# A change to a kernel

A Trainium2 kernel in raw Bass. Each change is traced through the code before it is run; then its result is given, and at the end why.

## The inputs

From the reference program:

~~~python
kernel_name = 'mk_seq_preln_d2_jaxref_r8_7530a3'
~~~

The reference program's inputs, by name, type and shape:

~~~text
L0_attn_h: float32 [4, 1024, 128]
L0_attn_Wqvk: float32 [128, 384]
L0_attn_Wo: float32 [128, 128]
L0_ffn_router_w: float32 [128, 8]
L0_ffn_gate_proj: float32 [8, 128, 352]
L0_ffn_up_proj: float32 [8, 128, 352]
L0_ffn_down_proj: float32 [8, 352, 128]
L1_attn_w_q: float32 [128, 128]
L1_attn_w_k: float32 [128, 32]
L1_attn_w_v: float32 [128, 32]
L1_attn_w_o: float32 [128, 128]
L1_attn_g: float32 [128]
L1_ffn_W1: float32 [128, 512]
L1_ffn_b1: float32 [512]
L1_ffn_quantum_phases: float32 [512]
L1_ffn_quantum_weights_real: float32 [512]
L1_ffn_quantum_weights_imag: float32 [512]
L1_ffn_W2: float32 [512, 128]
L1_ffn_b2: float32 [128]
~~~

## The kernel

This version passes the check below. Parts that the changes do not touch are left out, as marked.

~~~python
from contextlib import ExitStack
import numpy as np
# ... lines 3 to 8 stand in the diff
AX = mybir.AxisListType.X
P = 128
B, S, D = 4, 1024, 128
H, HD, KV = 16, 8, 4
T = B * S // P
GT = 4
NG = T // GT
GW = GT * P
# ... lines 17 to 19 left out
FC = F1 // P
LN_EPS = 1e-5
RMS_EPS = float(np.finfo(np.float32).eps)
# ... lines 23 to 31 stand in the diff
TWO_PI = 2.0 * np.pi
C1 = 6.28125
# ... lines 34 to 40 stand in the diff
        self.eng, self.sem, self.start, self.n, self.own_wait = eng, sem, 0, 0, own_wait
    def done(self, ins):
        self.n += 1
        ins.then_inc(self.sem, 1)
        self.eng.wait_ge(self.sem, self.start + self.n)
        if self.own_wait:
            self.eng.nop(nofuse=True)
    def loop(self, turn, each):
        self.first = self.start + self.n
        self.start, self.n = self.first + turn * each, 0
# ... lines 51 to 53 left out
class Heads:
    def __init__(self, causal, letters):
        self.causal = causal
# ... lines 57 to 66 left out
    def keys(self, i):
        return P * (i + 1) if self.causal else S
    def order(self, letters):
        out, count, borrowed = [], dict.fromkeys("abpmsctn", 0), []
        for at, letter in enumerate(letters):
# ... lines 72 to 87 left out
            else:
                kind = {"n": "ON", "s": "MC"}[letter]
# ... lines 90 to 97 left out
EARLY = {
    "tensor": [{1: (0, 0), 3: (0, 1), 6: (0, 2), 8: (0, 3)}, {1: (0, 0), 3: (0, 1), 6: (0, 2), 7: (1, 0), 9: (1, 1)}],
    "vector": [{0: (0, 0), 3: (0, 1), 5: (0, 2), 8: (0, 3)}, {0: (0, 0), 3: (0, 1), 5: (0, 2), 6: (1, 0), 9: (1, 1), 11: (1, 2)}],
# ... lines 101 to 114 stand in the diff
        def sem(name):
            return ctx.enter_context(nc.semaphore(name))
# ... lines 117 to 143 stand in the diff
        wg = sb("wg", [P, E, F0])
        wu = sb("wu", [P, E, F0])
        wd = sb("wd", [P, len(FCH), E, D])
        wq1 = sb("wq1", [P, D])
        wk1 = sb("wk1", [P, KV * HD])
        wv1 = sb("wv1", [P, KV * HD])
# ... lines 150 to 173 left out
        tokens = sb("tokens", [P, GT, D])
        tokens2 = sb("tokens2", [P, GT, D])
# ... lines 176 to 184 stand in the diff
        rb = sb("rb", [P, GT, E])
        rc = sb("rc", [P, GT, E])
# ... lines 187 to 195 left out
        cos_th = sb("cos_th", [P, FC])
        coef = sb("coef", [P, FC])
# ... lines 198 to 203 stand in the diff
            return 2 * (unit % 2)
# ... lines 205 to 218 stand in the diff
            s[l]["parts_written"] = [sem(f"parts_written{l}_{half}") for half in range(2)]
        loaded = [[sem(f"loaded{l}_{k}") for k in range(SLOTS)] for l in range(2)]
        pre = {n: sem("pre_" + n) for n in
               ("attn_staged", "a_turned", "a_ready", "wo_out", "stats", "rstd", "normed", "turned", "h_ready",
                "logits", "shifted", "exped", "ranked", "weights")}
        moe = {n: sem("moe_" + n) for n in ("gate", "up", "silu", "mul", "down", "acc")}
        ff = {n: sem("ff_" + n) for n in
              ("attn_staged", "a_turned", "a_ready", "wo_out", "added", "stats", "rstd", "normed", "turned", "h_ready",
               "hidden", "arg", "hid", "turns", "reduced", "sine", "mixed", "relu", "y_out", "y_ready", "stored")}
        theta = {n: sem("theta_" + n) for n in ("reduced", "sines")}
# ... lines 229 to 235 left out
            (b2r[:, :], b2.rearrange("(a d) -> a d", a=1).broadcast_to([P, D])), (ropeT[:, :], rope),
        ]
# ... lines 238 to 245 stand in the diff
        def _(sp):
            for b in range(B):
                tiles = slice(b * BT, (b + 1) * BT)
                sp.dma_start(x[:, tiles, :], x_dram[:, tiles, :]).then_inc(x_in[b], 16)
            for semaphore in starting:
                sp.sem_inc(semaphore, 1)
            sp.sem_inc(ff["y_out"], FC)
# ... lines 253 to 274 stand in the diff
                for q in range(2):
                    load(0, q)
                sp.wait_ge(sl["v_taken"], NG + AT_ONE)
                for half in range(2):
                    sp.wait_ge(sl["parts_written"][half], 32 * (NG // 2))
                load(0, 2)
                negmax_rows(0, 0)
                def batch(b, final):
                    for q in range(4):
                        g = 4 * b + q
                        if q == 0 or not final:
                            sp.wait_ge(sl["o_turned"], 2 * g + AT_ONE)
                            load(b if q == 0 else b + 1, (q + 3) % 4)
                        if q < 3 or not final:
                            negmax_rows((q + 1) % 4, g + 1)
                with sp.Fori(0, B - 1) as b:
                    batch(b, False)
                batch(B - 1, True)
            with sp.Fori(0, NG) as u:
                sp.wait_ge(ff["y_ready"], u + 1 + AT_ONE)
                sp.dma_start(out_dram[:, bass.ts(u, GT), :], y[:, :, :]).then_inc(ff["stored"], 16)
            sp.wait_ge(ff["stored"], 16 * NG + AT_ONE)
        @block.gpsimd
# ... lines 298 to 317 stand in the diff
                apart(pool)
                own.done(pool.tensor_scalar(rtmp[:, :], mv[:, :, 1], LN_EPS, 1.0, ALU.add, ALU.mult))
                pool.tensor_tensor(rstd[:, :], rtmp[:, :], power[:, :], ALU.pow).then_inc(done, 1)
            def inverse_of_batches():
                for b in range(B):
                    pool.wait_ge(s[0]["stats_ready"], b + 1)
                    apart(pool)
                    tiles = slice(b * BT, (b + 1) * BT)
                    own.done(pool.tensor_scalar(rtmp_b[:, tiles], mv_all[:, tiles, 1], LN_EPS, 1.0, ALU.add, ALU.mult))
                    own.done(pool.tensor_tensor(rstd_all[:, tiles], rtmp_b[:, tiles], power_b[:, :], ALU.pow))
                    pool.sem_inc(rstd_first if b == 0 else s[0]["rstd_ready"], 1)
            def inverse_rms(u):
# ... lines 330 to 338 left out
                own.done(pool.tensor_tensor(rstd_all[:, bass.ts(u, GT)], rms[:, :], rtmp1[:, :], ALU.mult))
                pool.sem_inc(s[1]["rstd_ready"], 1)
            def write_parts(l):
                sl = s[l]
                rows_k = P if l == 0 else KV * HD
                with pool.Fori(0, NG // 2) as v:
                    for half in range(2):
                        u = 2 * v + half
                        pool.wait_ge(sl["split_done"], 2 * u + 2 + AT_ONE)
                        pool.dma_start(q_parts[l][:, :, bass.ts(u, GW)].rearrange("c p n -> p c n"),
# ... lines 349 to 355 stand in the diff
            inverse(pre["stats"], pre["rstd"], 0)
            with pool.Fori(0, NG - 1) as u:
# ... lines 358 to 363 left out
            def turn_counts(u, c):
                pool.wait_ge(ff["arg"], FC * u + c + 1 + AT_ONE)
                apart(pool)
                own.done(pool.tensor_scalar(turns[:, c, :], arg[:, c, :], 1.0, ROUND, ALU.mult, ALU.add))
                pool.tensor_scalar(turns[:, c, :], turns[:, c, :], -ROUND, 1.0,
                                   ALU.add, ALU.mult).then_inc(ff["turns"], 1)
            def add_b2(u):
                pool.wait_ge(ff["stored"], 16 * u + AT_ONE)
# ... lines 372 to 393 left out
        def _(pe):
            def turn(src, bank, done):
                for k in range(GT):
                    last = pe.transpose(ps[:, bank, k * P:(k + 1) * P], src[:, k, :], ident[:, :])
                last.then_inc(done, 1)
            def project(l):
                sl = s[l]
                if l == 0:
                    wq, wv, wk = (wqvk[:, n * D:(n + 1) * D] for n in range(3))
# ... lines 403 to 409 stand in the diff
                def projected(u, half):
                    h, bank = (hT, aT)[half], 4 * half
                    pe.wait_ge(sl["h_ready"], u + 1)
                    if not isinstance(u, int) or u >= 2:
                        pe.wait_ge(read, 2 * u - 2 + AT_ONE)
                        pe.wait_ge(sl["v_taken"], u - 1 + AT_ONE)
                    pe.matmul(ps[:, bank + 1, :], wq, h[:, :], start=True, stop=True).then_inc(sl["q_out"], 1)
                    pe.matmul(ps[0:rk, bank + 2, :], wk, h[:, :], start=True, stop=True).then_inc(sl["k_out"], 1)
# ... lines 418 to 432 left out
                pe.wait_ge(read, 2 * NG - 2 + AT_ONE)
                pe.wait_ge(sl["v_taken"], NG - 1 + AT_ONE)
            def attention(l):
                sl, hd = s[l], LAYERS[l]
                G, nB = hd.G, 4 * hd.G
                rows = HD + 1
# ... lines 439 to 456 stand in the diff
                        if kind == "ON":
                            pe.wait_ge(sl["attn_done"], 2 * g + h + 1 + AT_ONE)
                        else:
                            pe.wait_ge(sl["negmaxT_ready"], g + 2)
                def free(k, g):
# ... lines 462 to 464 left out
                    pe.wait_ge(sl["max_done"], n - 1)
                def pass_b(g, q, m, j):
                    i = 4 * m + j
                    n = nB * g + i
                    h, t = hd.groups[m]
# ... lines 470 to 482 stand in the diff
                    c = hd.cols(m)
                    if t == 0:
                        pe.wait_ge(sl["o_copied"], 2 * g + h + AT_ONE)
                    for j in range(4):
                        n = nB * g + 4 * m + j
                        pe.wait_ge(sl["exp_done"], n + 4)
                        kj = j if l == 0 else 0
                        last = pe.matmul(ps[32 * j:32 * j + rows, PV_BANK, c:HALF],
                                         V[:, q, t, kj * rows:(kj + 1) * rows],
                                         probs[:, (4 * m + j) % PR, c:HALF],
                                         start=(t == 0), stop=(m == hd.last_of_half[h]), skip_group_check=True)
# ... lines 494 to 501 stand in the diff
                    for k in range(4):
                        last = pe.transpose(ps[:, bank, k * P:(k + 1) * P], oT[:, k * P:(k + 1) * P], ident[:, :])
                    last.then_inc(sl["o_turned"], 1)
                def quad_loaded(b, q):
                    pe.wait_ge(loaded[l][q], 16 * QUAD_LOADS * (b + 1))
                quad_loaded(0, 0)
                for n in range(32):
                    pass_a(0, 0, n // 8, n % 8)
                quad_loaded(0, 1)
                for n in range(8):
                    if n == 2:
                        pe.wait_ge(sl["max_done"], 32 + 2)
# ... lines 514 to 516 left out
                    pass_a(1, 1, 0, n)
                def batch(b, final):
# ... lines 519 to 525 stand in the diff
                            elif ev[0] == "A":
                                k = ev[1]
                                if k == 0:
                                    for kind, h in hd.readers[32]:
                                        assert kind == "ON"
                                        pe.wait_ge(sl["attn_done"], 2 * g + h - 1 + AT_ONE)
                                if more_1:
                                    borrowed(k, g)
                                if k < 24 and more_1:
                                    pass_a(g + 1, (q + 1) % 4, 1 + k // 8, k % 8)
                                if k >= 24 and more_2:
                                    if k == 24:
                                        quad_loaded(b + (q >= 2), (q + 2) % 4)
                                    pass_a(g + 2, (q + 2) % 4, 0, k % 8)
                            elif ev[0] == "PV":
                                pv(g, q, ev[1])
                                if final and q == 3 and ev[1] in EARLY["tensor"][l]:
                                    pe.wait_ge(sl["max_done"], 32 * NQ)
                                    (prepare, ff_prepare)[l](*EARLY["tensor"][l][ev[1]], early=True)
                            elif ev[0] == "MT" and more_1:
                                free(ev[2], g)
                                pe.wait_ge(sl["attn_done"], 2 * g + ev[3] + AT_ONE)
                                negmax_turn(g + 1, turn_bank(ev[2]))
                            elif ev[0] == "OT":
                                free(ev[2], g)
# ... lines 551 to 557 stand in the diff
                batch(B - 1, True)
                pe.wait_ge(sl["attn_done"], 2 * NQ + AT_ONE)
            def prepare(u, stage, early=False):
                first, second = (1, 3) if early else (6, 7)
                if stage == 0:
                    pe.wait_ge(pre["attn_staged"], u + 1)
                    pe.wait_ge(pre["h_ready"], u)
                    turn(tokens, first, pre["a_turned"])
# ... lines 566 to 581 left out
            def gate_up(u, e):
                for c, (f, w) in enumerate(FCH):
                    n = 3 * (E * u + e) + c
                    par = (3 * e + c) % 2
# ... lines 586 to 610 left out
            def ff_prepare(u, stage, early=False):
                first, second, third = (1, 3, 1) if early else (0, 1, 7)
# ... lines 613 to 635 left out
            def ff_out(u, c):
                pe.wait_ge(ff["relu"], FC * u + c + 1)
                if c == 0:
                    pe.wait_ge(ff["y_ready"], u + AT_ONE)
# ... lines 640 to 643 left out
            def feed_forward(u, before=True, now=True, following=True, more=True):
# ... lines 645 to 659 left out
                if before:
                    ff_out(u - 1, 2)
# ... lines 662 to 668 stand in the diff
            attention(0)
            with pe.Fori(0, NG - 1) as u:
# ... lines 671 to 675 left out
            with pe.Fori(0, NG - 3) as v:
# ... lines 677 to 681 left out
        def _(act):
            act.dma_start(wqvk[:, :], Wqvk).then_inc(wqvk_in, 16)
            for dst, src in weights:
                act.dma_start(dst, src).then_inc(w_in, 16)
# ... lines 686 to 688 left out
            def project(l):
                sl = s[l]
                nh = H if l == 0 else KV
                rows = (P, P if l == 0 else KV * HD)
                def input_of(u, half):
# ... lines 694 to 697 left out
                    if l == 0:
                        act.activation(h[:, :], ps[:, 4 * half, :], ACT.Copy).then_inc(sl["h_ready"], 1)
# ... lines 700 to 702 left out
                def body(v, half, more):
# ... lines 704 to 706 left out
                    for n in range(2):
                        r = rows[n]
                        if l == 0:
                            act.wait_ge(sl[("q_out", "k_out")[n]], u + 1)
                            src = ps[0:r, 4 * half + 1 + n, :]
# ... lines 712 to 728 stand in the diff
                    input_of(half, half)
                for half in range(2):
                    body(0, half, True)
                with act.Fori(0, NG // 2 - 2) as v:
# ... lines 733 to 736 left out
            def attention(l):
                sl, hd = s[l], LAYERS[l]
                G, nB = hd.G, 4 * hd.G
# ... lines 740 to 747 stand in the diff
                    for q in range(4):
                        g = 4 * b + q
                        for ev in hd.events:
                            if ev[0] == "B":
                                m, j = ev[1], ev[2]
                                n = nB * g + 4 * m + j
                                c = hd.cols(m)
                                act.wait_ge(sl["scoresT"], n + 1)
                                if j == 0:
                                    act.wait_ge(sl["pv_done"], G * g + m + 1)
                                act.activation(probs[:, (4 * m + j) % PR, c:HALF], ps[:, B_BANKS[(4 * m + j) % 3], c:HALF],
                                               ACT.Exp, scale=SCALE).then_inc(sl["exp_done"], 1)
                            elif ev[0] == "OC":
                                act.wait_ge(sl["pv_done"], G * g + hd.last_of_half[ev[1]] + 3)
                                act.activation(oT[:, :], ps[:, PV_BANK, :], ACT.Copy)\
                                    .then_inc(sl["o_copied"], 1)
                            elif ev[0] == "PV" and final and q == 3 and ev[1] in EARLY["scalar"][l]:
                                (prepare, ff_prepare)[l](*EARLY["scalar"][l][ev[1]], early=True)
                            elif ev[0] == "MC" and not (final and q == 3):
                                negmax_copy(g + 1, turn_bank(ev[2]))
# ... lines 768 to 770 left out
            def prepare(u, stage, early=False):
                first = 1 if early else 6
                if stage == 0:
                    act.wait_ge(pre["a_turned"], u + 1)
                    act.activation(aT[:, :], ps[:, first, :], ACT.Copy).then_inc(pre["a_ready"], 1)
                elif stage == 2:
# ... lines 777 to 779 left out
                    act.activation(hT_all[:, bass.ts(u, GW)], ps[:, first, :], ACT.Copy).then_inc(pre["h_ready"], 1)
# ... lines 781 to 783 left out
            def experts(u, more):
                for e in range(E):
                    for c, (f, w) in enumerate(FCH):
                        n = 3 * (E * u + e) + c
                        par = (3 * e + c) % 2
                        act.wait_ge(moe["gate"], n + 1)
                        act.wait_ge(moe["mul"], n + 1)
                        act.activation(gated[0:w, par, :], ps[0:w, par, :], ACT.Silu).then_inc(moe["silu"], 1)
# ... lines 792 to 797 left out
            def ff_prepare(u, stage, early=False):
                first, third = (1, 1) if early else (0, 7)
                if stage == 0:
                    act.wait_ge(ff["a_turned"], u + 1 + AT_ONE)
                    act.activation(aT[:, :], ps[:, first, :], ACT.Copy).then_inc(ff["a_ready"], 1)
# ... lines 803 to 809 stand in the diff
                experts(u, True)
            experts(NG - 1, False)
# ... lines 812 to 845 left out
            with act.Fori(0, NG - 3) as v:
# ... lines 847 to 849 left out
            feed_forward(NG, now=False, following=False, more=False)
        @block.vector
# ... lines 852 to 858 stand in the diff
            def reduce_angle(dst, src):
                own.done(dve.tensor_scalar(tc1[:, :], src, 1.0 / TWO_PI, ROUND, ALU.mult, ALU.add))
                own.done(dve.tensor_scalar(tc1[:, :], tc1[:, :], ROUND, None, ALU.subtract))
                own.done(dve.scalar_tensor_tensor(tc2[:, :], tc1[:, :], -C1, src, ALU.mult, ALU.add))
                own.done(dve.scalar_tensor_tensor(tc2[:, :], tc1[:, :], -C2, tc2[:, :], ALU.mult, ALU.add))
# ... lines 864 to 887 left out
            def normalise(u, rstd_ready, dst, done):
                dve.wait_ge(rstd_ready, u + 1)
# ... lines 890 to 893 left out
            def project(l):
                sl = s[l]
                rows = (P, P if l == 0 else KV * HD)
# ... lines 897 to 907 left out
                def norm(u):
                    if l == 1:
                        dve.wait_ge(sl["rstd_ready"], u + 1 + AT_ONE)
# ... lines 911 to 914 left out
                    for k in range(GT):
                        last = dve.tensor_scalar(tokens[:, k, :], x[:, u * GT + k, :], mv_all[:, u * GT + k, 0:1],
                                                 rstd_all[:, bass.ds(u * GT + k, 1)], ALU.subtract, ALU.mult)
                    last.then_inc(sl["normed"], 1)
                def body(u, half, more):
                    src = [ps[0:rows[n], 4 * half + 1 + n, :] for n in range(2)]
# ... lines 921 to 941 stand in the diff
                norm(0)
                norm(1)
                if l == 0:
                    dve.wait_ge(sl["rstd_ready"], B - 1 + AT_ONE)
                with dve.Fori(0, NG // 2 - 1) as v:
# ... lines 947 to 950 left out
            def attention(l):
                sl, hd = s[l], LAYERS[l]
# ... lines 953 to 971 stand in the diff
                    own.done(dve.reciprocal(rden[:, :, :], o[:, :, :, HD]))
                    dst = attn[:, bass.ds(8 * b + 4 * h, 4), :]
                    dst = dst.rearrange("p k (a c i) -> p k a c i", a=4, c=4)
                    dst = dst[:, :, q, :, :] if l == 0 else dst[:, :, :, q, :]
                    dve.tensor_tensor(dst, o[:, :, :, 0:HD], rden[:, :, :].unsqueeze(3).broadcast_to([P, 4, 4, HD]),
                                      ALU.mult).then_inc(sl["attn_done"], 1)
# ... lines 978 to 982 left out
                def batch(b, final):
                    for q in range(4):
                        g = 4 * b + q
                        more_1, more_2 = not (final and q == 3), not (final and q >= 2)
                        for ev in hd.events:
                            if ev[0] == "A":
                                k = ev[1]
                                if k < 24 and more_1:
                                    row_max(g + 1, 1 + k // 8, k % 8, (q + 1) % 2)
                                if k >= 24 and more_2:
                                    row_max(g + 2, 0, k % 8, q % 2)
                                if k == 23 and more_1:
                                    negmax_split(g + 1, (q + 1) % 2)
                            elif ev[0] == "PV" and final and q == 3 and ev[1] in EARLY["vector"][l]:
                                dve.wait_ge(sl["attn_done"], 2 * 4 + AT_ONE)
# ... lines 998 to 1004 stand in the diff
                own.end_loop(B - 1, per)
                batch(B - 1, True)
            def over_e(a):
                return a.unsqueeze(2).broadcast_to([P, GT, E])
            def prepare(u, stage, early=False):
                second = 3 if early else 7
                if stage == 0:
                    dve.tensor_copy(tokens[:, :, :], attn[:, bass.ts(u, GT), :]).then_inc(pre["attn_staged"], 1)
# ... lines 1013 to 1020 left out
                elif stage == 3:
# ... lines 1022 to 1024 left out
                    dve.tensor_tensor(ra[:, :, :], lg, over_e(r1[:, :]), ALU.subtract).then_inc(pre["shifted"], 1)
# ... lines 1026 to 1046 left out
            def multiply(u, e):
                for c, (f, w) in enumerate(FCH):
                    n = 3 * (E * u + e) + c
                    par = (3 * e + c) % 2
                    if c == 0 and e:
                        dve.wait_ge(moe["down"], E * u + e - 1 + AT_ONE)
# ... lines 1053 to 1056 left out
            def accumulate(u, e):
                n = E * u + e
                dve.wait_ge(moe["down"], n + 1 + AT_ONE)
# ... lines 1060 to 1067 left out
            def statistics_rms(u):
                dve.wait_ge(s[1]["rstd_ready"], u + AT_ONE)
# ... lines 1070 to 1078 left out
                dve.tensor_copy(mv_all[:, bass.ts(u, GT), :], mv1[:, :, :]).then_inc(s[1]["stats_ready"], 1)
# ... lines 1080 to 1096 left out
            def ff_prepare(u, stage, early=False):
                second = 3 if early else 1
                if stage == 0:
                    dve.wait_ge(ff["a_turned"], u + AT_ONE)
                    dve.tensor_copy(tokens[:, :, :], attn[:, bass.ts(u, GT), :]).then_inc(ff["attn_staged"], 1)
# ... lines 1102 to 1113 left out
            dve.wait_ge(s[0]["attn_done"], 2 * NQ + AT_ONE)
# ... lines 1115 to 1123 left out
            dve.wait_ge(s[1]["attn_done"], 2 * NQ + AT_ONE)
# ... lines 1125 to 1164 left out
def rope_table():
# ... lines 1166 to 1170 left out
    return np.ascontiguousarray(np.tile(factor.T, (H, 1)), dtype=np.float32)
# ... lines 1172 to 1187 left out
~~~

## The check

Each version is built for the chip and then run in the instruction-level simulator with its race detector on. The run must end, and the outputs must be finite and agree with the reference within bounds. A version can fail by a data race, a semaphore race, a deadlock, NaN or inf, wrong values, a read of memory that it has not written, or a refusal by the build. The simulator fills memory that was never written with NaN and refuses most reads of bytes that still belong to an earlier tile.

## Change 1, to the kernel above

~~~diff
--- before.py
+++ after.py
@@ -3,6 +3,7 @@
 import concourse.bass as bass
 from concourse import mybir
 F32 = mybir.dt.float32
+F32R = mybir.dt.float32r
 BF16 = mybir.dt.bfloat16
 ALU = mybir.AluOpType
 ACT = mybir.ActivationFunctionType
@@ -23,9 +24,11 @@
 SCALE = 1.0 / float(np.sqrt(D))
 MASKED = -1e30
 NQ = B * 4
-SPL = 3
-CROSS = SPL * SPL * HD
+SPL = 2
+ROWS = SPL * SPL * HD
+CROSS = ROWS + 1
 KROWS = CROSS + SPL
+LANE = 64
 SLOTS = 4
 PR = 8
 HALF = 512
@@ -34,7 +37,6 @@
 C2 = float(TWO_PI - C1)
 ROUND = 12582912.0
 PI_IN = 3.1415925
-TWO_ONES = float(np.uint32(0x3F803F80).view(np.float32))
 AT_ONE = 1
 class Chain:
     def __init__(self, eng, sem, own_wait=False):
@@ -101,14 +103,15 @@
     "scalar": [{2: (0, 0), 7: (0, 2), 9: (0, 3)}, {2: (0, 0), 7: (0, 1), 8: (1, 0)}],
 }
 LAYERS = [Heads(True, ORDERS[0]), Heads(False, ORDERS[1])]
-QUAD_LOADS = 2 * SPL * SPL + 1
+QUAD_LOADS = 4 * SPL * SPL + 1
 def build(nc, h_in, Wqvk, Wo0, router_w, gate_proj, up_proj, down_proj, w_q, w_k, w_v, w_o, g_rms,
           W1, b1, phases, w_real, w_imag, W2, b2, rope, out):
-    q_parts = [nc.dram_tensor(f"q_parts{l}", (SPL, P, B * S), BF16, kind="Internal").ap() for l in range(2)]
-    k_parts = [nc.dram_tensor(f"k_parts{l}", (SPL, r, B * S), BF16, kind="Internal").ap()
+    q_parts = [nc.dram_tensor(f"q_parts{l}", (SPL, P, B * S), F32, kind="Internal").ap() for l in range(2)]
+    k_parts = [nc.dram_tensor(f"k_parts{l}", (SPL, r, B * S), F32, kind="Internal").ap()
                for l, r in enumerate((P, KV * HD))]
     x_dram = h_in.rearrange("b (t p) d -> p (b t) d", p=P)
     out_dram = out.rearrange("b (t p) d -> p (b t) d", p=P)
+    q_at, k_at = (nc.bump_sbuf(SLOTS * 2 * S * 4)[0] for _ in range(2))
     with ExitStack() as ctx:
         def sb(name, shape, dt=F32):
             return ctx.enter_context(nc.sbuf_tensor(name, shape, dt))
@@ -117,27 +120,27 @@
         x = sb("x", [P, T, D])
         attn = sb("attn", [P, T, D])
         v1 = sb("v1", [P, T, H * (HD + 1)])
-        Q = sb("Q", [P, SLOTS, 4, S], BF16)
-        K = sb("K", [P, SLOTS, 4, S], BF16)
+        Q = nc.alloc_sbuf_tensor_at("Q", [P, SLOTS, 2, S], F32R, offset=q_at)
+        K = nc.alloc_sbuf_tensor_at("K", [P, SLOTS, 2, S], F32R, offset=k_at)
+        spare = nc.alloc_sbuf_tensor_at("spare", [P, SLOTS * 2 * S], F32, offset=q_at)
+        spare_k = nc.alloc_sbuf_tensor_at("spare_k", [P, SLOTS * 2 * S], F32, offset=k_at)
         V = sb("V", [P, SLOTS, 8, 4 * (HD + 1)])
         probs = sb("probs", [P, PR, HALF])
         oT = sb("oT", [P, HALF])
         rowmax = sb("rowmax", [P, 2, 32])
-        negmax = sb("negmax", [P, SPL, 32], BF16)
-        negrest = sb("negrest", [P, 32])
-        negmaxT = sb("negmaxT", [SPL * 32, P], BF16)
+        negmax_w = sb("negmax_w", [P, P])
+        negmax = negmax_w[:, 0:SPL * 32].rearrange("p (a c n) -> p a c n", a=2, c=SPL)
+        negmaxT = sb("negmaxT", [SPL * 32, P])
         rden = sb("rden", [P, 4, 4])
-        spare = Q[:, :, :, :].rearrange("p s j n -> p (s j n)").bitcast(F32)
         hT_all = spare[:, 0:B * S]
         acts = spare[:, B * S:B * S + 6 * GW].rearrange("p (a c n) -> p a c n", a=2, c=len(FCH))
         gated = spare[:, B * S + 6 * GW:B * S + 8 * GW].rearrange("p (a n) -> p a n", a=2)
         act1 = spare[:, B * S:B * S + FC * GW].rearrange("p (c n) -> p c n", c=FC)
-        spare_k = K[:, :, :, :].rearrange("p s j n -> p (s j n)").bitcast(F32)
         hid, arg, turns = (spare_k[:, n * FC * GW:(n + 1) * FC * GW].rearrange("p (c n) -> p c n", c=FC)
                            for n in range(3))
         ident = sb("ident", [P, P])
-        identb = sb("identb", [P, P], BF16)
-        causal = sb("causal", [P, P], BF16)
+        identb = sb("identb", [P, 2, P], BF16)
+        causal = sb("causal", [P, 2, P], BF16)
         wqvk = sb("wqvk", [P, 3 * D])
         wo0 = sb("wo0", [P, D])
         wr = sb("wr", [P, E])
@@ -176,9 +179,7 @@
         hT = sb("hT", [P, GW])
         aT = sb("aT", [P, GW])
         qk32 = probs[:, 0:2, :]
-        rest = probs[:, 2:4, :]
-        parts = spare[:, B * S:B * S + 2 * SPL * GW].bitcast(BF16)\
-            .rearrange("p (two a c n) -> p two a c n", two=2, a=2, c=SPL)
+        parts = spare[:, B * S:B * S + 4 * SPL * GW].rearrange("p (two a c n) -> p two a c n", two=2, a=2, c=SPL)
         ew = sb("ew", [P, T, E])
         lower = sb("lower", [P, E, E])
         ra = sb("ra", [P, GT, E])
@@ -198,6 +199,10 @@
         argb = sb("argb", [P, FC])
         y = sb("y", [P, GT, D])
         ps = ctx.enter_context(nc.psum_tensor("ps", [P, 8, 512], F32))
+        def column(j, i):
+            return 16 * (j % 2) + 8 * (j // 2) + i
+        def lane(j, rows):
+            return slice(LANE * (j % 2), LANE * (j % 2) + rows)
         def score_a(n):
             return ps[:, 2 * n:2 * n + 2, :].rearrange("p b n -> p (b n)")
         def turn_bank(unit):
@@ -205,14 +210,14 @@
         PV_BANK, B_BANKS = 6, (4, 5, 7)
         x_in = [sem(f"x_in{b}") for b in range(B)]
         wqvk_in, w_in = sem("wqvk_in"), sem("w_in")
-        consts, k_ones = sem("consts"), sem("k_ones")
+        consts, k_ones, pads = sem("consts"), sem("k_ones"), sem("pads")
         rstd_first = sem("rstd_first")
         vec, pool_own = sem("vector_own"), sem("gpsimd_own")
         names = ("normed", "turned", "h_ready", "stats_ready", "rstd_ready", "q_out", "k_out", "v_out",
-                 "qk_sb", "v_taken", "hi_done", "rest_done", "mid_done", "split_done", "scores", "max_done",
+                 "qk_sb", "v_taken", "hi_done", "split_done", "scores", "max_done",
                  "negmax_ready", "negmaxT_psum", "negmaxT_ready", "negmax_rows", "scoresT", "exp_done", "pv_done",
                  "o_copied", "o_turned", "attn_done")
-        from_one = ("rstd_ready", "qk_sb", "v_taken", "rest_done", "split_done", "o_copied", "o_turned",
+        from_one = ("rstd_ready", "qk_sb", "v_taken", "split_done", "o_copied", "o_turned",
                     "attn_done")
         s = [{n: sem(f"{n}{l}") for n in names} for l in range(2)]
         for l in range(2):
@@ -238,8 +243,8 @@
         starting = [s[l][n] for l in range(2) for n in from_one] + [moe["down"]] + \
             [ff[n] for n in ("arg", "y_ready", "a_turned", "stored")]
         block = ctx.enter_context(nc.Block())
-        def ones_rows(a, b):
-            return K[64:96, a:b, :, :].rearrange("p s j n -> p (s j n)").bitcast(F32)
+        def slots(tile, a, b):
+            return tile[:, a * 2 * S:b * 2 * S]
         def apart(eng):
             eng.nop(nofuse=True)
         @block.sync
@@ -253,22 +258,33 @@
             for l in range(2):
                 sl = s[l]
                 def load(b, q):
-                    for a in range(SPL):
-                        heads = q_parts[l][a, :, bass.ts(b, S)].rearrange("(h i) n -> i h n", i=HD)
-                        heads = heads[:, 4 * q:4 * q + 4, :] if l == 0 else heads[:, q:H:KV, :]
-                        for r in range(SPL):
-                            row = (a * SPL + r) * HD
-                            sp.dma_start(Q[row:row + HD, q, :, :], heads).then_inc(loaded[l][q], 16)
-                            keys = k_parts[l][r, :, bass.ts(b, S)].rearrange("(h i) n -> i h n", i=HD)
-                            keys = keys[:, 4 * q:4 * q + 4, :] if l == 0 else keys[:, q:q + 1, :]
-                            sp.dma_start(K[row:row + HD, q, 0:keys.shape[1], :], keys).then_inc(loaded[l][q], 16)
+                    for par in range(2):
+                        for a in range(SPL):
+                            heads = q_parts[l][a, :, bass.ts(b, S)].rearrange("(h i) n -> i h n", i=HD)
+                            heads = heads[:, 4 * q + par:4 * q + 4:2, :] if l == 0 else heads[:, q + KV * par:H:2 * KV, :]
+                            for r in range(SPL):
+                                row = LANE * par + (a * SPL + r) * HD
+                                sp.dma_start(Q[row:row + HD, q, :, :].bitcast(F32), heads).then_inc(loaded[l][q], 16)
+                                keys = k_parts[l][r, :, bass.ts(b, S)].rearrange("(h i) n -> i h n", i=HD)
+                                keys = keys[:, 4 * q + par:4 * q + 4:2, :] if l == 0 else keys[:, q:q + 1, :]
+                                sp.dma_start(K[row:row + HD, q, 0:keys.shape[1], :].bitcast(F32), keys)\
+                                    .then_inc(loaded[l][q], 16)
                     w = (HD + 1) * (4 if l == 0 else 1)
                     sp.dma_start(V[:, q, :, 0:w], v1[:, bass.ts(b, 8), w * q:w * q + w]).then_inc(loaded[l][q], 16)
                 def negmax_rows(q, g):
                     sp.wait_ge(sl["negmaxT_ready"], g + 1)
-                    sp.dma_start(Q[CROSS:KROWS, q, :, :].rearrange("c j (i n) -> c (j i) n", n=P),
-                                 negmaxT[:, :]).then_inc(sl["negmax_rows"], 16)
-                sp.wait_ge(k_ones, 2)
+                    for par in range(2):
+                        rows = Q[LANE * par + CROSS:LANE * par + KROWS, q, :, :].bitcast(F32)
+                        sp.dma_start(rows.rearrange("c j (i n) -> c (j i) n", n=P),
+                                     negmaxT[32 * par:32 * par + 32, :]).then_inc(sl["negmax_rows"], 16)
+                if l == 0:
+                    sp.wait_ge(k_ones, 3)
+                    for par in range(2):
+                        row = LANE * par + ROWS
+                        for a in (0, 2):
+                            sp.dma_start(slots(spare_k, a, a + 2)[row:row + 1, :], slots(spare, 0, 2)[row:row + 1, :])\
+                                .then_inc(pads, 16)
+                    sp.wait_ge(pads, 64)
                 sp.wait_ge(sl["v_taken"], 2 + AT_ONE)
                 for half in range(2):
                     sp.wait_ge(sl["parts_written"][half], 32)
@@ -298,20 +314,24 @@
         def _(pool):
             own = Chain(pool, pool_own, own_wait=True)
             own.done(pool.memset(ident[:, :], 0.0))
-            own.done(pool.memset(identb[:, :], 0.0))
-            own.done(pool.memset(causal[:, :], 0.0))
+            own.done(pool.memset(negmax_w[:, :], 0.0))
+            own.done(pool.memset(identb[:, :, :], 0.0))
+            own.done(pool.memset(causal[:, :, :], 0.0))
             own.done(pool.memset(lower[:, :, :], 0.0))
             own.done(pool.memset(power[:, :], -0.5))
             own.done(pool.memset(power_b[:, :], -0.5))
-            for m in (ident, identb):
-                pool.affine_select(out=m[:, :], in_=m[:, :], compare_op=ALU.not_equal, fill=1.0, base=0,
-                                   pattern=[[-1, P]], channel_multiplier=1).then_inc(consts, 1)
-            pool.affine_select(out=causal[:, :], in_=causal[:, :], compare_op=ALU.is_ge, fill=MASKED, base=0,
-                               pattern=[[-1, P]], channel_multiplier=1).then_inc(consts, 1)
+            own.done(pool.affine_select(out=ident[:, :], in_=ident[:, :], compare_op=ALU.not_equal, fill=1.0, base=0,
+                                        pattern=[[-1, P]], channel_multiplier=1))
+            for par in range(2):
+                rows = slice(LANE * par, LANE * par + LANE)
+                own.done(pool.affine_select(out=identb[rows, :, :], in_=identb[rows, :, :], compare_op=ALU.not_equal,
+                                            fill=1.0, base=0, pattern=[[LANE, 2], [-1, P]], channel_multiplier=1))
+                own.done(pool.affine_select(out=causal[rows, :, :], in_=causal[rows, :, :], compare_op=ALU.is_ge,
+                                            fill=MASKED, base=0, pattern=[[LANE, 2], [-1, P]], channel_multiplier=1))
             pool.affine_select(out=lower[:, :, :], in_=lower[:, :, :], compare_op=ALU.is_ge, fill=1.0, base=0,
                                pattern=[[-1, E], [1, E]], channel_multiplier=0).then_inc(consts, 1)
             pool.memset(v1[:, :, HD::HD + 1], 1.0).then_inc(consts, 1)
-            pool.wait_ge(consts, 5)
+            pool.wait_ge(consts, 2)
             apart(pool)
             def inverse(ready, done, u):
                 pool.wait_ge(ready, u + 1)
@@ -349,7 +369,7 @@
                                        parts[:, half, 0, :, :]).then_inc(sl["parts_written"][half], 16)
                         pool.dma_start(k_parts[l][:, :, bass.ts(u, GW)].rearrange("c p n -> p c n"),
                                        parts[0:rows_k, half, 1, :, :]).then_inc(sl["parts_written"][half], 16)
-            own.done(pool.memset(ones_rows(0, 2), TWO_ONES))
+            own.done(pool.memset(slots(spare_k, 0, 2), 1.0))
             pool.sem_inc(k_ones, 1)
             inverse_of_batches()
             write_parts(0)
@@ -403,7 +423,7 @@
                     rk, wd_v = P, D
                 else:
                     wq, wk, wv, rk, wd_v = wq1[:, :], wk1[:, :], wv1[:, :], KV * HD, KV * HD
-                read = sl["rest_done"] if l == 0 else sl["qk_sb"]
+                read = sl["split_done"] if l == 0 else sl["qk_sb"]
                 def turned(u, half):
                     pe.wait_ge(sl["normed"], u + 1)
                     turn(tokens, 4 * half, sl["turned"])
@@ -439,18 +459,19 @@
                 def pass_a(quad, slot, j, i):
                     n = 32 * quad + 8 * j + i
                     buf = score_a(i % 2)
-                    kj = j if l == 0 else 0
+                    kj = j // 2 if l == 0 else 0
                     if not isinstance(n, int) or n >= 2:
                         pe.wait_ge(sl["max_done"], n - 1)
                     w = hd.keys(i)
                     for c in range(0, w, 512):
                         e = min(c + 512, w)
                         diag = hd.causal and e == w
-                        last = pe.matmul(buf[:, c:e], Q[0:CROSS, slot, j, i * P:(i + 1) * P],
-                                         K[0:CROSS, slot, kj, c:e], start=True, stop=not diag)
+                        last = pe.matmul(buf[:, c:e], Q[lane(j, CROSS), slot, j // 2, i * P:(i + 1) * P],
+                                         K[lane(j, CROSS), slot, kj, c:e], start=True, stop=not diag)
                         if diag:
-                            last = pe.matmul(buf[:, w - P:w], identb[:, :], causal[:, :],
-                                             start=False, stop=True)
+                            for part in range(2):
+                                last = pe.matmul(buf[:, w - P:w], identb[lane(j, LANE), part, :],
+                                                 causal[lane(j, LANE), part, :], start=False, stop=part == 1)
                     last.then_inc(sl["scores"], 1)
                 def borrowed(k, g):
                     for kind, h in hd.readers[k]:
@@ -470,13 +491,15 @@
                     c = hd.cols(m)
                     bank = B_BANKS[i % 3]
                     pe.wait_ge(sl["exp_done"], n + 1 if i or nB % 3 == 0 else n + 3)
-                    kj = j if l == 0 else 0
+                    kj = j // 2 if l == 0 else 0
                     diag = hd.diagonal(m)
-                    last = pe.matmul(ps[:, bank, c:HALF], K[0:KROWS, q, kj, t * P:(t + 1) * P],
-                                     Q[0:KROWS, q, j, h * HALF + c:(h + 1) * HALF], start=True, stop=not diag)
+                    last = pe.matmul(ps[:, bank, c:HALF], K[lane(j, KROWS), q, kj, t * P:(t + 1) * P],
+                                     Q[lane(j, KROWS), q, j // 2, h * HALF + c:(h + 1) * HALF],
+                                     start=True, stop=not diag)
                     if diag:
-                        last = pe.matmul(ps[:, bank, c:c + P], causal[:, :], identb[:, :],
-                                         start=False, stop=True)
+                        for part in range(2):
+                            last = pe.matmul(ps[:, bank, c:c + P], causal[lane(j, LANE), part, :],
+                                             identb[lane(j, LANE), part, :], start=False, stop=part == 1)
                     last.then_inc(sl["scoresT"], 1)
                 def pv(g, q, m):
                     h, t = hd.groups[m]
@@ -494,8 +517,7 @@
                     last.then_inc(sl["pv_done"], 1)
                 def negmax_turn(g, bank):
                     pe.wait_ge(sl["negmax_ready"], g + 1)
-                    pe.transpose(ps[0:SPL * 32, bank, 0:P // 2].bitcast(BF16),
-                                 negmax[:, :, :].rearrange("p c n -> p (c n)"), identb[:, :])\
+                    pe.transpose(ps[:, bank, 0:P], negmax_w[:, :], ident[:, :])\
                         .then_inc(sl["negmaxT_psum"], 1)
                 def out_turn(g, h, bank):
                     pe.wait_ge(sl["o_copied"], 2 * g + h + 1 + AT_ONE)
@@ -519,7 +541,7 @@
                     for q in range(4):
                         g = 4 * b + q
                         more_1, more_2 = not (final and q == 3), not (final and q >= 2)
-                        pe.wait_ge(sl["negmax_rows"], 16 * (g + 1))
+                        pe.wait_ge(sl["negmax_rows"], 32 * (g + 1))
                         for ev in hd.events:
                             if ev[0] == "B":
                                 pass_b(g, q, ev[1], ev[2])
@@ -551,7 +573,7 @@
                                 pe.wait_ge(sl["attn_done"], 2 * g + ev[1] + AT_ONE)
                                 pe.wait_ge(sl["negmaxT_ready"], g + 1 + (ev[3] if more_1 else 0))
                                 out_turn(g, ev[1], turn_bank(ev[2]))
-                pe.wait_ge(sl["rest_done"] if l == 0 else sl["qk_sb"], 2 * NG + AT_ONE)
+                pe.wait_ge(sl["split_done"] if l == 0 else sl["qk_sb"], 2 * NG + AT_ONE)
                 pe.wait_ge(sl["v_taken"], NG + AT_ONE)
                 with pe.Fori(0, B - 1) as b:
                     batch(b, False)
@@ -662,7 +684,7 @@
                     ff_out(u - 1, 3)
                 if now:
                     ff_out(u, 0)
-            pe.wait_ge(consts, 5)
+            pe.wait_ge(consts, 2)
             pe.wait_ge(wqvk_in, 16)
             project(0)
             pe.wait_ge(w_in, 16 * len(weights))
@@ -712,17 +734,13 @@
                         else:
                             act.wait_ge(sl["qk_sb"], 2 * u + n + 1 + AT_ONE)
                             src = qk32[0:r, n, :]
-                        act.activation(parts[0:r, half, n, 0, :], src, ACT.Copy).then_inc(sl["hi_done"], 1)
+                        act.activation(parts[0:r, half, n, 0, :].bitcast(F32R), src, ACT.Copy)\
+                            .then_inc(sl["hi_done"], 1)
                     act.wait_ge(sl["v_out"], u + 1)
                     act.activation(v1[:, bass.ts(u, GT), 0:nh * (HD + 1)]
                                    .rearrange("p t (h i) -> p t h i", i=HD + 1)[:, :, :, 0:HD],
                                    ps[:, 4 * half + 3, 0:GT * nh * HD].rearrange("p (t h i) -> p t h i", t=GT, i=HD),
                                    ACT.Copy).then_inc(sl["v_taken"], 1)
-                    for n in range(2):
-                        r = rows[n]
-                        act.wait_ge(sl["rest_done"], 2 * u + n + 1 + AT_ONE)
-                        act.activation(parts[0:r, half, n, 1, :], rest[0:r, n, :], ACT.Copy)\
-                            .then_inc(sl["mid_done"], 1)
                     if more:
                         input_of(u + 2, half)
                 for half in range(2):
@@ -740,8 +758,8 @@
                 def negmax_copy(g, bank):
                     act.wait_ge(sl["negmaxT_psum"], g + 1)
                     if not isinstance(g, int) or g > 0:
-                        act.wait_ge(sl["negmax_rows"], 16 * g)
-                    act.activation(negmaxT[:, :], ps[0:SPL * 32, bank, 0:P // 2].bitcast(BF16),
+                        act.wait_ge(sl["negmax_rows"], 32 * g)
+                    act.activation(negmaxT[:, :], ps[0:SPL * 32, bank, 0:P],
                                    ACT.Copy).then_inc(sl["negmaxT_ready"], 1)
                 negmax_copy(0, turn_bank(1))
                 def batch(b, final):
@@ -803,7 +821,8 @@
                 else:
                     act.wait_ge(ff["turned"], u + 1)
                     act.activation(hT_all[:, bass.ts(u, GW)], ps[:, third, :], ACT.Copy).then_inc(ff["h_ready"], 1)
-            act.wait_ge(consts, 5)
+            act.wait_ge(consts, 2)
+            act.wait_ge(ff["stored"], AT_ONE)
             project(0)
             attention(0)
             with act.Fori(0, NG - 1) as u:
@@ -852,7 +871,8 @@
         def _(dve):
             own = Chain(dve, vec)
             dve.sem_inc(moe["mul"], 2)
-            dve.memset(ones_rows(2, 4), TWO_ONES).then_inc(k_ones, 1)
+            dve.memset(slots(spare_k, 2, 4), 1.0).then_inc(k_ones, 1)
+            dve.memset(slots(spare, 0, 2), 0.0).then_inc(k_ones, 1)
             dve.sem_inc(moe["acc"], 2)
             for l in range(2):
                 dve.sem_inc(s[l]["pv_done"], 2)
@@ -921,21 +941,16 @@
                     if l == 1:
                         for n, out_sem in enumerate(("q_out", "k_out")):
                             dve.wait_ge(sl[out_sem], u + 1)
-                            dve.wait_ge(sl["rest_done"], 2 * u + AT_ONE)
+                            dve.wait_ge(sl["split_done"], 2 * u + AT_ONE)
                             dve.tensor_tensor(qk32[0:rows[n], n, :], src[n], ropeT[0:rows[n], half * GW:(half + 1) * GW],
                                               ALU.mult).then_inc(sl["qk_sb"], 1)
                             src[n] = qk32[0:rows[n], n, :]
                     if more:
                         norm(u + 2)
-                    dve.wait_ge(sl["split_done"], 2 * u + AT_ONE)
                     for n in range(2):
                         dve.wait_ge(sl["hi_done"], 2 * u + n + 1)
-                        dve.tensor_tensor(rest[0:rows[n], n, :], src[n], parts[0:rows[n], half, n, 0, :], ALU.subtract)\
-                            .then_inc(sl["rest_done"], 1)
-                    for n in range(2):
-                        dve.wait_ge(sl["mid_done"], 2 * u + n + 1)
-                        dve.tensor_tensor(parts[0:rows[n], half, n, 2, :], rest[0:rows[n], n, :],
-                                          parts[0:rows[n], half, n, 1, :], ALU.subtract).then_inc(sl["split_done"], 1)
+                        dve.tensor_tensor(parts[0:rows[n], half, n, 1, :], src[n], parts[0:rows[n], half, n, 0, :],
+                                          ALU.subtract).then_inc(sl["split_done"], 1)
                 if l == 0:
                     for b in range(B):
                         statistics_of_batch(b)
@@ -953,19 +968,16 @@
                 def row_max(quad, j, i, par):
                     n = 32 * quad + 8 * j + i
                     dve.wait_ge(sl["scores"], n + 1)
-                    dve.tensor_reduce(rowmax[:, par, 8 * j + i:8 * j + i + 1], score_a(i % 2)[:, 0:hd.keys(i)],
+                    dve.tensor_reduce(rowmax[:, par, column(j, i):column(j, i) + 1], score_a(i % 2)[:, 0:hd.keys(i)],
                                       AX, ALU.max).then_inc(sl["max_done"], 1)
                 def negmax_split(g, par):
                     dve.wait_ge(sl["max_done"], 32 * g + 32)
                     if not isinstance(g, int) or g > 0:
                         dve.wait_ge(sl["negmaxT_psum"], g)
-                    mx = rowmax[:, par, :]
-                    own.done(dve.tensor_scalar(negmax[:, 0, :], mx, -1.0, None, ALU.mult))
-                    own.done(dve.scalar_tensor_tensor(negrest[:, :], mx, -1.0, negmax[:, 0, :],
-                                                      ALU.mult, ALU.subtract))
-                    own.done(dve.tensor_copy(negmax[:, 1, :], negrest[:, :]))
-                    dve.tensor_tensor(negmax[:, 2, :], negrest[:, :], negmax[:, 1, :], ALU.subtract)\
-                        .then_inc(sl["negmax_ready"], 1)
+                    mx = rowmax[:, par, :].rearrange("p (a n) -> p a n", a=2)
+                    own.done(dve.tensor_scalar(negmax[:, :, 0, :].bitcast(F32R), mx, -1.0, None, ALU.mult))
+                    dve.scalar_tensor_tensor(negmax[:, :, 1, :], mx, -1.0, negmax[:, :, 0, :],
+                                             ALU.mult, ALU.subtract).then_inc(sl["negmax_ready"], 1)
                 def normalise_out(g, b, q, h, bank):
                     dve.wait_ge(sl["o_turned"], 2 * g + h + 1 + AT_ONE)
                     o = ps[:, bank, :].rearrange("p (k j c) -> p k j c", k=4, c=32)
@@ -998,7 +1010,7 @@
                                 (prepare, ff_prepare)[l](*EARLY["vector"][l][ev[1]], early=True)
                             elif ev[0] == "ON":
                                 normalise_out(g, b, q, ev[1], turn_bank(ev[2]))
-                per = 4 * (3 + 2)
+                per = 4 * (1 + 2)
                 with dve.Fori(0, B - 1) as b:
                     own.loop(b, per)
                     batch(b, False)
~~~

### Trace

1. Hunks in order.
   - Constants: `SPL = 2`, ROWS 32, CROSS 33, KROWS 35, LANE 64. `QUAD_LOADS = 4 * SPL * SPL + 1`.
   - `q_parts`/`k_parts` become F32. Q/K become F32R `[P, 4, 2, S]` at bumped offsets, with F32 aliases `spare` and `spare_k`.
   - negmax becomes a view of `negmax_w`; identb/causal gain a part axis; parts is 4096 floats wide; `rest` goes.
   - Semaphores: `rest_done` and `mid_done` go, `pads` arrives.
   - SP: loads per parity, two negmax DMAs, pad rows. Pool: constants, `consts` 5 to 2.
   - PE: lanes, two-part diagonal, full transpose. ACT: one split part, a wait on `ff["stored"]`. DVE: memsets, one residual, column order, `per`.

2. Bytes. A Q partition was 4·4·1024·2 = 32768 and is now 4·2·1024·4 = 32768; K is the same. `parts` starts at float 4096 and takes 4·2·512 = 4096, so it ends at 8192, exactly the end of `spare`. Growth elsewhere is small.

3. Load counts. `load` runs par 2 × a 2 × r 2 × two DMAs = 16, plus V, giving 17; QUAD_LOADS is 4·4+1 = 17. Layer 0, q=3, par 1: slice `13:16:2` gives heads 13 and 15. Layer 1, q=3, par 1: `7:16:8` gives 7 and 15, which are q+4j for j = 1 and 3. `j // 2` picks the right entry; layer 1 keys go to entry 0 of both lanes and `kj` is 0 there.

4. Does pass A read an unwritten row? It reads rows 0:33 and 64:97. Rows 32 and 96 are not loaded.
   - For K, Pool and DVE write 1.0 to all slots; after `sp.wait_ge(k_ones, 3)`, SP copies zeros from `spare` slots 0 and 1 over rows 32 and 96 of all four slots. That is four DMAs, 64 increments, matching `pads, 64`.
   - For Q slots 0 and 1, the DVE zero memset covers the row. For slots 2 and 3, layer 0 parts cover all 128 rows of all 4096 floats. Zero times finite is zero.
   - In layer 1, Q row 32 holds hT_all data in slots 0 and 1 and parts or expert leftovers in slots 2 and 3, all previously written. K's zero and one rows are untouched by loads, which end at rows 31 and 95. No NaN enters.

5. Is row 32 ordered for PE? Slots 0 and 1: SP waited for `k_ones` and `pads` before the loads, and PE waits for `loaded`. Slots 2 and 3: SP waits for both `parts_written` totals before `load(0, 2)`, and Pool writes only after `split_done`. The chain holds in both layers.

6. Negmax layout. `column(j, i)` for j=3, i=7 is 16+8+7 = 31. The view gives transpose row 32a+16c+n. `negmaxT[32 * par:32 * par + 32, :]` is c-major with n = 8(j//2)+i; the destination c, (j i), n over rows 33 and 34 has the same order. K rows 33 and 34 are ones. Pass A stops before row 33, so a negmax DMA for that slot does not meet it. Columns 64..127 of `negmax_w` are zeroed by Pool, so the full transpose reads written bytes.

7. Negmax counts. Each g posts 32. ACT waits `32 * g` before rewriting negmaxT, PE waits `32 * (g + 1)`. At g=0 PE needs 32, at g=15 it needs 512. ACT's wait keeps rounds apart, so no later DMA fills an earlier count.

8. Does dropping waits break the initial increments? `split_done` receives SP's starting 1, and DVE in layer 0 no longer waits for it. DVE waits for `hi_done`, which ACT posts after `act.wait_ge(ff["stored"], AT_ONE)`. `stored` is last in `starting`, so SP's other starting increments precede it. This also orders ACT's `v_taken`. Closed.

9. Projection reuse. For u ≥ 2, PE waits `split_done` at 2u-2+1: at u=2 this is 3, both residuals of u=0. Each residual follows ACT's hi read through `hi_done`, so both readers of the PSUM banks are finished. In layer 1, DVE rewrites qk32 after `split_done` 2u+1, and ACT's reads of u-1 were already awaited through `hi_done`. At NG=8 the end wait is 17.

10. qk32 aliases probs. Layer 1 PE waits only `qk_sb`; could ACT's first Exp overwrite qk32 while DVE subtracts? PE pass B waits `negmax_rows`, issued by SP after all parts were written, hence after all of `split_done`. Closed. The wider parts now overlap gated; the later projection is reached through the DVE norm, PE and `hi_done` path, after the multiplies.

11. Row tiles. The Trainium skill's PSUM page says different row tiles must not write one bank at once. A score matmul uses lane 0 or 64, and both diagonal parts use `lane(j, LANE)`, the same 64-row half. Reuse of the bank by another j waits for `max_done` or `exp_done`. CROSS of 33 spans two 32-row groups in the same half.

12. Diagonal values. Per lane, p+64·part-col gives identity and mask rows 64·part+p, provided p counts from the slice's start; the Trainium skill does not say. The slices and the per-lane calls are consistent with that reading. Two parts sum to the full mask; 0 × -1e30 is 0.

13. Operands. Each score or diagonal matmul pairs F32R with F32R or bf16 with bf16. The hi parts are written as F32R; F32 writes go through aliases or bitcast DMAs. The residual part keeps precision close to fp32. The builder's view of these aliases and of `bump_sbuf` is not shown.

14. Chains and constants. `negmax_split` holds one `own.done`, `normalise_out` one per half: 4·(1+2) = 12 equals `per`. Remaining `consts` increments are lower and v1, total 2; ident, identb and causal finish earlier through `own.done`.

15. Weighing. Counts, rows and orders all close. The riskiest access is pass A's unloaded row 32, closed by the pads DMAs, the spare memset and `sp.wait_ge(pads, 64)`. The residue is a build refusal of the F32R views. The forecast is a pass.

Verdict before the run: it passes the check (chance of passing: 76 in 100).

### Result

The version read memory that it had not written, or went out of bounds.

~~~text
RuntimeError: Attempt to read data for sbuf tensor Q_49 (id: 9) accessed memory that's potentially conflicting with
  - spare_51 (line 125, 
~~~

## Trying a fix

The message is cut. A read of Q_49 met bytes held by spare_51, allocated at line 125; 9 is Q's id. The change makes `Q` and `spare` separate tensors at `q_at`. `load` writes rows 0:32 and 64:96 through `Q`, but pass A reads `CROSS` = 33 rows per lane. Rows 32 and 96 were last written through `spare`, by the zero memset or the parts. Being written does not make them Q's. K has the same slip: rows 32 to 34 and 96 to 98 come only through `spare_k`. The repair must write all these rows through `Q` and `K`, again for Q after each reuse of `spare`. Doing it in `load` covers both layers. Returning to one tensor with views would also do, but could meet a build rule on F32R producers.

~~~diff
--- before.py
+++ after.py
@@ -104,5 +104,5 @@
 }
 LAYERS = [Heads(True, ORDERS[0]), Heads(False, ORDERS[1])]
-QUAD_LOADS = 4 * SPL * SPL + 1
+QUAD_LOADS = 4 * SPL * SPL + 3
 def build(nc, h_in, Wqvk, Wo0, router_w, gate_proj, up_proj, down_proj, w_q, w_k, w_v, w_o, g_rms,
           W1, b1, phases, w_real, w_imag, W2, b2, rope, out):
@@ -270,4 +270,6 @@
                                 sp.dma_start(K[row:row + HD, q, 0:keys.shape[1], :].bitcast(F32), keys)\
                                     .then_inc(loaded[l][q], 16)
+                        pad = LANE * par + ROWS
+                        sp.dma_start(Q[pad:pad + 1, q, :, :].bitcast(F32), heads[0:1, :, :]).then_inc(loaded[l][q], 16)
                     w = (HD + 1) * (4 if l == 0 else 1)
                     sp.dma_start(V[:, q, :, 0:w], v1[:, bass.ts(b, 8), w * q:w * q + w]).then_inc(loaded[l][q], 16)
@@ -283,7 +285,9 @@
                         row = LANE * par + ROWS
                         for a in (0, 2):
-                            sp.dma_start(slots(spare_k, a, a + 2)[row:row + 1, :], slots(spare, 0, 2)[row:row + 1, :])\
+                            keep = K[row:row + 3, a:a + 2, :, :].rearrange("p s j n -> p (s j n)").bitcast(F32)
+                            sp.dma_start(keep[0:1, :], slots(spare, 0, 2)[row:row + 1, :]).then_inc(pads, 16)
+                            sp.dma_start(keep[1:3, :], slots(spare_k, a, a + 2)[row + 3:row + 5, :])\
                                 .then_inc(pads, 16)
-                    sp.wait_ge(pads, 64)
+                    sp.wait_ge(pads, 128)
                 sp.wait_ge(sl["v_taken"], 2 + AT_ONE)
                 for half in range(2):
~~~

Every Q and K row that a score matmul reads is now written last through its own tensor. A load posts 16 + 2 + 1 = 19 times, matching `QUAD_LOADS`; the pads post eight times, 128. Q's extra row is a finite query part multiplied by K's zero, and follows the same waits as the other loaded rows. K's ones come from the unused rows 35, 36, 99 and 100. The risks are an ownership rule stricter than last writer, the small DMA shapes, and a later fault so far hidden. Chance of passing: 69 in 100.

The patched version passed the check.

The run confirms the ownership cause; it did not go to a chip. The program's scores stay as before: K's rows get the same ones and zeros again, and Q's rows 32 and 96 meet zeros, so the patch only quiets the check. It adds two DMAs to each load, though one pair per slot and layer would do. No run tested the Q and K hunks apart. The feared "build rule on F32R producers" was a guess.

## Why change 1 failed

The rule comes from the check's text: most reads are refused where the bytes still belong to an earlier tile, and the run bears out that a second tensor placed on the same bytes counts as another owner. Before the change, `spare` was a bitcast view of `Q` itself, so there was one owner, and all 72 cross rows were loaded. By the code only the checker objects: the failing version already held finite bytes there against `K` zeros, behind `k_ones`, `pads` and `loaded`, and for slots 2 and 3 also behind `parts_written`.

The trace in hindsight. Step 4 went wrong. It says "For Q slots 0 and 1, the DVE zero memset covers the row" and ends "No NaN enters". It asked whether the bytes were written and finite, and not under which tensor. The check states that second test, and in the first lane the loads' `row:row + HD` ends at 32 while pass A reads up to row 33 (96 and 97 in the second).

Step 4 repeated this for slots 2 and 3, for layer 1 and for `K`. Step 5 argued the order of these writes, which does not change their owner. Step 13 noticed the aliases but left them as "not shown". Step 15 called row 32 the riskiest access, yet took it as closed by the pads DMAs, the `spare` memset and the `pads` wait, none of which writes that row under `Q`. The patched version adds that write to each load. The counts in steps 2, 3 and 7 hold for the failing version.

To carry over. When separate tensors share bytes, as when a bitcast view becomes a tensor allocated at the same offset, list for everything an instruction reads the name under which it was last written; padding rows that no load covers are easily missed.
